# A change to a kernel

A Trainium2 kernel in raw Bass for eight cores. Each change is traced through the code before it is run; then its result is given, and at the end why.

## The inputs

From the reference program:

~~~python
kernel_name = 'mk_seq_postln_d1_jaxref_1024_58aef8'
def setup_inputs(seed: int = 0):
    np.random.seed(seed)
    _w = jnp.asarray
    def _L0_attn_setup():
        import jax, jax.numpy as jnp
        import numpy as np
        B, S, D, H = (2, 2048, 1024, 16)
        HD = D // H
        def _rope_cos_sin(seq_len, head_dim, base=10000.0):
            i = jnp.arange(head_dim // 2, dtype=jnp.float32)
            theta = base ** (-2.0 * i / head_dim)
            m = jnp.arange(seq_len, dtype=jnp.float32)
            ang = jnp.outer(m, theta)
            return (jnp.cos(ang), jnp.sin(ang))
        def _apply_rope(x, cos, sin):
            xr = x[..., 0::2]
            xi = x[..., 1::2]
            c = cos[None, :, None, :]
            s = sin[None, :, None, :]
            out_r = xr * c - xi * s
            out_i = xr * s + xi * c
            return jnp.stack([out_r, out_i], axis=-1).reshape(x.shape)
        key = jax.random.key(seed)
        ks = jax.random.split(key, 7)
        sc = 1.0 / np.sqrt(D)
        return {'x': jax.random.normal(ks[0], (B, S, D), dtype=jnp.float32), 'wq_w': jax.random.normal(ks[1], (D, D), dtype=jnp.float32) * sc, 'wq_b': jax.random.normal(ks[2], (D,), dtype=jnp.float32) * 0.01, 'wk_w': jax.random.normal(ks[3], (D, D), dtype=jnp.float32) * sc, 'wk_b': jax.random.normal(ks[4], (D,), dtype=jnp.float32) * 0.01, 'wv_w': jax.random.normal(ks[5], (D, D), dtype=jnp.float32) * sc, 'wv_b': jax.random.normal(ks[6], (D,), dtype=jnp.float32) * 0.01}
    _L0_attn_in = _L0_attn_setup()
    def _L0_ffn_setup():
        import jax, jax.numpy as jnp
        import numpy as np
        FP8_MAX = 448.0
        SCALE = 1.0
        _FP8_DTYPE = getattr(jnp, 'float8_e4m3fn', jnp.float16)
        def quantize_e4m3(t, scale):
            return jnp.clip(t / scale, -FP8_MAX, FP8_MAX).astype(_FP8_DTYPE)
        key = jax.random.key(seed)
        kx, kw = jax.random.split(key)
        B, N, C, F = (8, 4096, 1024, 1024)
        x = jax.random.normal(kx, (B, N, C), dtype=jnp.float32)
        weight = jax.random.normal(kw, (F, C), dtype=jnp.float32) * 0.02
        bias = jnp.zeros((F,), dtype=jnp.float32)
        return {'x': x, 'weight': weight, 'bias': bias}
    _L0_ffn_in = _L0_ffn_setup()
    _d = {
        "L0_attn_x": _L0_attn_in["x"],
        "L0_attn_wq_w": _L0_attn_in["wq_w"],
        "L0_attn_wq_b": _L0_attn_in["wq_b"],
        "L0_attn_wk_w": _L0_attn_in["wk_w"],
        "L0_attn_wk_b": _L0_attn_in["wk_b"],
        "L0_attn_wv_w": _L0_attn_in["wv_w"],
        "L0_attn_wv_b": _L0_attn_in["wv_b"],
        "L0_ffn_weight": _L0_ffn_in["weight"],
        "L0_ffn_bias": _L0_ffn_in["bias"],
    }
    _x0 = _d["L0_attn_x"]
    _d["L0_attn_x"] = jax.random.normal(jax.random.fold_in(jax.random.key(seed), 1), (8, 2048, 1024), dtype=_x0.dtype)
    del _x0
    return _d
~~~

## The kernel

This version passes the check below.

~~~python
import numpy as np
import ml_dtypes
import concourse.bass as bass
import concourse.mybir as mybir
from concourse.bass_utils import run_bass_kernel_spmd
from contextlib import ExitStack
F32 = mybir.dt.float32
BF16 = mybir.dt.bfloat16
F8 = mybir.dt.float8e4
AF = mybir.ActivationFunctionType
ALU = mybir.AluOpType
B, S, D, H, HD = 8, 2048, 1024, 16, 64
NT = S // 128
NC = D // 128
NP = H // 2
SHIFT = -8.0
EPS = 1e-5
SWAP = [k ^ 1 for k in range(32)]
NB = 32
NSTEP = NB * NT
SPLIT = 30
def block_of(b):
    return b // 8, (b % 8) // 2, b % 2
JOBS = []
JIDX = {}
FILL = {}
JEND = {}
MMS = {"K": 8, "Q": 8, "V": 16, "T": 4, "F": 8}
def place(job, n0, n1):
    j = len(JOBS)
    JOBS.append(job)
    JIDX[job] = j
    total = MMS[job[0]]
    lo = 0
    for n in range(n0, n1):
        hi = total * (n - n0 + 1) // (n1 - n0)
        if hi > lo:
            FILL.setdefault(n, []).append((j, lo, hi))
            lo = hi
    JEND[j] = n1 - 1
def place_run(jobs, n0, n1):
    ticks = 8 * len(jobs)
    t = 0
    for n in range(n0, n1):
        end = ticks * (n - n0 + 1) // (n1 - n0)
        while t < end:
            job, lo = jobs[t // 8], t % 8
            hi = min(8, lo + end - t)
            w = MMS[job[0]] // 8
            if lo == 0:
                JIDX[job] = len(JOBS)
                JOBS.append(job)
            j = JIDX[job]
            FILL.setdefault(n, []).append((j, lo * w, hi * w))
            t += hi - lo
            if hi == 8:
                JEND[j] = n
for _n, _jobs in ((-1, [("K", 0, 0), ("Q", 0, 0)]), (0, [("V", 0, 0), ("V", 0, 1)]), (1, [("K", 1, 0)]),
                  (2, [("Q", 1, 0), ("K", 0, 1)]), (3, [("V", 0, 2), ("V", 0, 3)]), (4, [("K", 1, 1)]),
                  (5, [("Q", 0, 1)]), (6, [("K", 0, 2)]), (7, [("V", 0, 4), ("V", 0, 5)]), (8, [("K", 1, 2)]),
                  (9, [("Q", 1, 1)]), (10, [("K", 0, 3)]), (11, [("V", 0, 6), ("V", 0, 7)]), (12, [("K", 1, 3)])):
    for _job in _jobs:
        place(_job, _n, _n + 1)
FIRST = len(JOBS)
_run = [("Q", _p, _c) for _c in (2, 3) for _p in (0, 1)]
for _g in range(1, 4):
    _run += [("K", 2 * _g, _c) for _c in range(4)] + [("Q", 2 * _g, 0)] + [("V", _g, _i) for _i in range(8)]
    _run += [("K", 2 * _g + 1, _c) for _c in range(4)] + [("Q", 2 * _g + 1, 0)]
    _run += [("Q", _p, _c) for _c in range(1, 4) for _p in (2 * _g, 2 * _g + 1)]
place_run(_run, 13, 428)
LAST_QKV = len(JOBS) - 1
GROUPS = []
BN1, Y1, BN2, OUT, RS1, RS2 = {}, {}, {}, {}, {}, {}
def at(table, n, what):
    table.setdefault(n, []).append(what)
def layernorm1(tiles, bn, rs, y):
    GROUPS.append(tuple(tiles))
    at(RS1, rs, len(GROUPS) - 1)
    for k, t in enumerate(tiles):
        at(BN1, bn + k, t)
        at(Y1, y + k, t)
def transpose(t, n):
    place(("T", t, 0), n, n + 1)
    place(("T", t, 1), n, n + 1)
def second(t, bn, rs, out):
    at(BN2, bn, t)
    at(RS2, rs, t)
    at(OUT, out, t)
for _t, _n in ((0, 418), (2, 424), (4, 450), (6, 456), (8, 481), (10, 484), (12, 498)):
    layernorm1((_t, _t + 1), _n, _n + 3, _n + 4)
transpose(0, 432)
transpose(1, 434)
_n = 436
for _t in range(6):
    place_run([("F", _t, 0), ("F", _t, 1)], _n, _n + 8)
    _n += 8
    transpose(_t + 2, _n - 1)
place_run([("F", 6, 0), ("F", 6, 1)], 484, 490)
transpose(8, 490)
place_run([("F", 7, 0), ("F", 7, 1)], 490, 495)
transpose(9, 495)
for _t, _n in ((8, 495), (9, 500), (10, 504)):
    place_run([("F", _t, 0), ("F", _t, 1)], _n, _n + (5 if _t == 8 else 4))
    transpose(_t + 2, _n + (5 if _t == 8 else 4))
place_run([("F", 11, 0), ("F", 11, 1)], 508, 512)
transpose(13, 512)
place(("F", 12, 0), 512, 513)
place(("F", 12, 1), 514, 515)
place(("F", 13, 0), 515, 516)
place(("F", 13, 1), 516, 517)
for _t in range(12):
    _n = JEND[JIDX["F", _t, 1]]
    second(_t, _n + 1, _n + 3, _n + 4)
second(12, 517, 518, 519)
second(13, 518, 519, 520)
TAIL = 14
for _t in (14, 15):
    layernorm1((_t,), 514, 515, 516)
    transpose(_t, 518)
for _k, _t in enumerate((14, 15)):
    for _c2 in range(2):
        place(("F", _t, _c2), 519 + _k, 520 + _k)
    second(_t, 521 + _k, 522 + _k, 523 + _k)
NEND = 527
EVAC = {}
for _j in range(len(JOBS)):
    at(EVAC, JEND[_j], _j)
GROUP_OF = {t: gi for gi, ts in enumerate(GROUPS) for t in ts}
def on_act(j):
    kind = JOBS[j][0]
    return (j < FIRST and kind in "KQ") or (kind == "T" and JOBS[j][1] >= TAIL and JOBS[j][2] == 1)
def in_scores(j):
    return JOBS[j][0] == "T" and JOBS[j][1] >= TAIL
BANK, BEFORE = {}, {}
_turn = [j for j in range(len(JOBS)) if not in_scores(j)]
for _k, _j in enumerate(_turn):
    BANK[_j] = _k % 2
    BEFORE[_j] = _turn[_k - 2] if _k >= 2 else None
DVE_EVACS = np.cumsum([0 if on_act(j) else 1 for j in range(len(JOBS))]).tolist()
ACT_EVACS = np.cumsum([1 if on_act(j) else 0 for j in range(len(JOBS))]).tolist()
UNITS = [j for j, job in enumerate(JOBS) if job[0] in "KQ"]
UNIT = {JOBS[j]: u for u, j in enumerate(UNITS)}
PV_AT = {}
for _n in range(NSTEP + 2):
    _b, _kt = _n // NT, _n % NT
    if _b == 0 or _kt < 2 or _kt > 4 or _n >= NSTEP:
        PV_AT[_n] = [_n - 2] if _n >= 2 else []
    else:
        PV_AT[_n] = {2: [], 3: [_n - 3], 4: [_n - 3, _n - 2]}[_kt]
NORM_AT = {16 * (b + 1) + 1: b for b in range(NB)}
NRM_READ, NRM_DONE = [], []
for _b in range(NB):
    _base = NRM_DONE[-1] if _b else 0
    NRM_READ.append(_base + (3 if _b >= SPLIT else 2))
    NRM_DONE.append(NRM_READ[-1] + 1)
NQ = 16
QUANT_AT = {70 + 20 * q: q for q in range(NQ)}
def needs(t):
    return 24 + 2 * (t // 4) + 1 if t < 12 else 30 + (t - 12) // 2
def q_read(g, hp, c):
    return 16 * (8 * g + 2 * c + hp + 1)
def build_nc():
    nc = bass.Bass("TRN2", target_bir_lowering=False)
    def hin(name, shape, dt=F32):
        return nc.dram_tensor(name, list(shape), dt, kind="ExternalInput").ap()
    x_h = hin("x", (4, 128, 4, D))
    xt_h = hin("xTc", (4, 128, NC, 512))
    wq_h = hin("wqg", (NP, 128, NC, 128))
    wk_h = hin("wkg", (NP, 128, NC, 128))
    wv_h = hin("wvg", (4, 128, NC, 256))
    wf_h = hin("wfh", (NQ, 128, 512))
    bq_h = hin("bq", (128, 8))
    bk_h = hin("bk", (128, 8))
    bv_h = hin("bvrep", (128, D))
    bf_h = hin("bfrep", (128, D))
    tab_h = hin("tab", (128, 4, 2, 512), BF16)
    eyb_h = hin("eyebf", (128, 128), BF16)
    out_h = nc.dram_tensor("out", [S, D], F32, kind="ExternalOutput").ap()
    base = 16512
    top = [base]
    def sb(name, shape, dt=F32, offset=None):
        size = int(np.prod(shape[1:])) * {F32: 4, BF16: 2, F8: 1}[dt]
        if offset is None:
            offset = top[0]
            top[0] += (size + 31) // 32 * 32
        return nc.alloc_sbuf_tensor_at(name, list(shape), dt, offset=offset)
    eyebf = sb("eyebf_s", (128, 128), BF16)
    eye8 = sb("eye8", (128, 128), F8)
    bq_s = sb("bq_s", (128, 8))
    bk_s = sb("bk_s", (128, 8))
    rc_s = sb("rc_s", (128, 8))
    bn = sb("bn", (128, 8, 12))
    mv = sb("mv", (128, 8, 2))
    lnv = sb("lnv", (128, 8))
    rstd = sb("rstd", (128, 8))
    nmr = sb("nmr", (128, 8))
    xr = sb("xr", (128, NT, D))
    xT_at = top[0]
    xT = sb("xT", (128, 4, NC, 512), BF16)
    kT = sb("kT", (128, 2, 2, S), BF16)
    qT = sb("qT", (128, 2, S), BF16)
    va = sb("va", (128, 2, NT, 260), BF16)
    tab = sb("tab_s", (128, 4, 2, 512), BF16)
    PT = sb("PT", (128, 4, 1024), BF16)
    wk = sb("wk", (128, 2, NC, 128), BF16)
    wq = sb("wq", (128, 2, NC, 128), BF16)
    wv = sb("wv", (128, NC, 256), BF16)
    wfq = sb("wfq", (128, NC, D), BF16)
    bv_s = sb("bv_s", (128, D))
    wst = sb("wst", (128, 2, 512))
    w16 = sb("w16", (128, 512))
    w8 = sb("w8", (128, 3, 512), F8)
    wd = sb("wd", (128, 512), BF16)
    on_s = sb("on_s", (128, 512))
    raw = sb("raw", (128, 2, 512), BF16)
    t1 = sb("t1", (128, 2, 512), BF16)
    t2 = sb("t2", (128, 2, 512), BF16)
    t3 = sb("t3", (128, 2, 512), BF16)
    assert top[0] <= 229344, top[0]
    bf_s = sb("bf_s", (128, D), offset=xT_at)
    zf = sb("zf", (128, 4, D), offset=xT_at + 4096)
    yq8 = sb("yq8", (128, 2, D), F8, offset=xT_at + 20480)
    yqT = sb("yqT", (128, 2, NC, 128), BF16, offset=xT_at + 22528)
    with ExitStack() as ctx:
        ps_sc = ctx.enter_context(nc.psum_tensor("ps_sc", [128, 2, 1024], F32))
        ps_pv = ctx.enter_context(nc.psum_tensor("ps_pv", [128, 2, 512], F32))
        ps_j = ctx.enter_context(nc.psum_tensor("ps_j", [128, 2, 512], F32))
        def sem(name):
            return ctx.enter_context(nc.semaphore(name))
        ld_bias, ld_eye, ld_bf, ld_wv, ld_bvr = map(sem, ("ld_bias", "ld_eye", "ld_bf", "ld_wv", "ld_bvr"))
        ld_bv0 = sem("ld_bv0")
        ld_tab = [sem("ld_tab%d" % c) for c in range(4)]
        ld_wk = [sem("ld_wk%d" % c) for c in range(2)]
        ld_wq = [sem("ld_wq%d" % c) for c in range(2)]
        ld_x0b = sem("ld_x0b")
        ld_x = [sem("ld_x%d" % c) for c in range(4)]
        ld_xr = [sem("ld_xr%d" % c) for c in range(4)]
        ld_wf = [sem("ld_wf%d" % c) for c in range(2)]
        ones_ok, eye8_ok = map(sem, ("ones_ok", "eye8_ok"))
        job_mm, dve_out, act_out = map(sem, ("job_mm", "dve_out", "act_out"))
        rope = sem("rope")
        sc_done, exp_done, pv_done, nrm = map(sem, ("sc_done", "exp_done", "pv_done", "nrm"))
        wq_dve = sem("wq_dve")
        bn1, rs1, y_ok, yq_pool, yq_dve, ybf = map(sem, ("bn1", "rs1", "y_ok", "yq_pool", "yq_dve", "ybf"))
        bn2, rs2, nm_ok, o_act = map(sem, ("bn2", "rs2", "nm_ok", "o_act"))
        st_out = [sem("st_out%d" % c) for c in range(4)]
        block = ctx.enter_context(nc.Block())
        def bank_of(j):
            if in_scores(j):
                _, t, half = JOBS[j]
                return ps_sc.ap()[:, t - TAIL, half * 512:half * 512 + 512]
            return ps_j.ap()[:, BANK[j], :]
        def evicted(e, j):
            if on_act(j):
                e.wait_ge(act_out, ACT_EVACS[j])
            else:
                e.wait_ge(dve_out, DVE_EVACS[j])
        def bank_free(e, j):
            if in_scores(j):
                e.wait_ge(exp_done, NSTEP)
            elif BEFORE[j] is not None:
                evicted(e, BEFORE[j])
        def yq_ready(e, i):
            if i < TAIL:
                e.wait_ge(yq_pool, i + 1)
            else:
                e.wait_ge(yq_dve, i - TAIL + 1)
        @block.sync
        def _(e):
            e.dma_start(out=bk_s[:], in_=bk_h).then_inc(ld_bias, 16)
            e.dma_start(out=bq_s[:], in_=bq_h).then_inc(ld_bias, 16)
            e.wait_ge(ld_wk[0], 16)
            e.dma_start(out=tab[:, 0], in_=tab_h[:, 0]).then_inc(ld_tab[0], 16)
            e.wait_ge(ld_wq[0], 16)
            e.dma_start(out=bv_s[:, 0:256], in_=bv_h[:, 0:256]).then_inc(ld_bv0, 16)
            e.wait_ge(ld_wq[1], 16)
            e.dma_start(out=tab[:, 1], in_=tab_h[:, 1]).then_inc(ld_tab[1], 16)
            e.wait_ge(ld_x[1], 16)
            e.dma_start(out=tab[:, 2], in_=tab_h[:, 2]).then_inc(ld_tab[2], 16)
            e.wait_ge(ld_x[2], 16)
            e.dma_start(out=tab[:, 3], in_=tab_h[:, 3]).then_inc(ld_tab[3], 16)
            e.wait_ge(ld_x[3], 16)
            e.dma_start(out=bv_s[:, 256:1024], in_=bv_h[:, 256:1024]).then_inc(ld_bvr, 16)
            e.dma_start(out=eyebf[:], in_=eyb_h).then_inc(ld_eye, 16)
            def load_wf(q):
                if q >= 2:
                    e.wait_ge(wq_dve, 6 * (q - 2) + 4)
                e.dma_start(out=wst[:, q % 2, :], in_=wf_h[q]).then_inc(ld_wf[q % 2], 16)
            e.wait_ge(sc_done, 40)
            load_wf(0)
            load_wf(1)
            for q in range(2, NQ):
                load_wf(q)
            e.wait_ge(job_mm, LAST_QKV + 1)
            e.dma_start(out=bf_s[:], in_=bf_h).then_inc(ld_bf, 16)
            for i in range(NT):
                e.wait_ge(o_act, i + 1)
                e.dma_start(out=out_h[i * 128:(i + 1) * 128, :], in_=zf[:, i % 4, :]).then_inc(st_out[i % 4], 16)
            for c in range(4):
                e.wait_ge(st_out[c], 64)
        @block.gpsimd
        def _(e):
            e.dma_start(out=wk[:, 0], in_=wk_h[0]).then_inc(ld_wk[0], 16)
            e.dma_start(out=xT[:, 0, 0:4], in_=xt_h[0, :, 0:4]).then_inc(ld_x[0], 16)
            e.dma_start(out=xT[:, 0, 4:8], in_=xt_h[0, :, 4:8]).then_inc(ld_x0b, 16)
            e.dma_start(out=wq[:, 0], in_=wq_h[0]).then_inc(ld_wq[0], 16)
            e.dma_start(out=wv[:], in_=wv_h[0]).then_inc(ld_wv, 16)
            e.dma_start(out=wk[:, 1], in_=wk_h[1]).then_inc(ld_wk[1], 16)
            e.dma_start(out=wq[:, 1], in_=wq_h[1]).then_inc(ld_wq[1], 16)
            e.memset(va.ap().rearrange("p b t (h d) -> p (b t h) d", d=65)[:, :, 64:65], 1.0).then_inc(ones_ok, 1)
            for c in range(1, 4):
                e.dma_start(out=xT[:, c], in_=xt_h[c]).then_inc(ld_x[c], 16)
            for c in range(4):
                e.dma_start(out=xr[:, 4 * c:4 * c + 4, :], in_=x_h[c]).then_inc(ld_xr[c], 16)
            def load_k(p):
                e.wait_ge(job_mm, JIDX["K", p - 2, 3] + 1)
                e.dma_start(out=wk[:, p % 2], in_=wk_h[p]).then_inc(ld_wk[p % 2], 16)
            def load_q(p):
                e.wait_ge(job_mm, JIDX["Q", p - 2, 3] + 1)
                e.dma_start(out=wq[:, p % 2], in_=wq_h[p]).then_inc(ld_wq[p % 2], 16)
            for g in range(1, 4):
                load_k(2 * g)
                e.wait_ge(job_mm, JIDX["V", g - 1, 7] + 1)
                e.dma_start(out=wv[:], in_=wv_h[g]).then_inc(ld_wv, 16)
                load_k(2 * g + 1)
                load_q(2 * g)
                load_q(2 * g + 1)
            for gi, ts in enumerate(GROUPS):
                for i in ts:
                    e.wait_ge(y_ok, i + 1)
                    if i < TAIL:
                        if i >= 2:
                            e.wait_ge(job_mm, JIDX["T", i - 2, 1] + 1)
                        e.tensor_copy(yq8[:, i % 2, :], xr[:, i, :], saturate=False).then_inc(yq_pool, 1)
                if gi == 0:
                    e.wait_ge(ld_bf, 16)
                for i in ts:
                    if i < TAIL:
                        e.wait_ge(yq_pool, i + 1)
                    e.tensor_add(xr[:, i, :], xr[:, i, :], bf_s[:]).then_inc(ybf, 1)
        @block.tensor
        def _(e):
            e.wait_ge(ones_ok, 1)
            def job_part(j, lo, hi):
                job = JOBS[j]
                kind, total = job[0], MMS[job[0]]
                ps = bank_of(j)
                if lo == 0:
                    bank_free(e, j)
                if kind in "KQ":
                    _, p, c = job
                    w = wk if kind == "K" else wq
                    if lo == 0:
                        e.wait_ge(ld_wk[p % 2] if kind == "K" else ld_wq[p % 2], 16 * (p // 2 + 1))
                        e.wait_ge(ld_x[c], 16)
                    for cc in range(lo, hi):
                        if c == 0 and cc == 4:
                            e.wait_ge(ld_x0b, 16)
                        i = e.matmul(ps, w[:, p % 2, cc, :], xT[:, c, cc, :],
                                     start=(cc == 0), stop=(cc == NC - 1))
                elif kind == "V":
                    _, g, v = job
                    if lo == 0:
                        e.wait_ge(ld_wv, 16 * (g + 1))
                        e.wait_ge(ld_x[v // 2], 16)
                    for m in range(lo, hi):
                        st, cc = 2 * v + m // 8, m % 8
                        i = e.matmul(ps[:, (m // 8) * 256:(m // 8 + 1) * 256],
                                     xT[:, st // 4, cc, (st % 4) * 128:(st % 4 + 1) * 128], wv[:, cc, :],
                                     start=(m == 0), stop=(m == 15), skip_group_check=True)
                elif kind == "T":
                    _, t, half = job
                    if lo == 0:
                        yq_ready(e, t)
                        e.wait_ge(eye8_ok, 1)
                    for m in range(lo, hi):
                        ct = 4 * half + m
                        i = e.matmul(ps[:, m * 128:(m + 1) * 128], yq8[:, t % 2, ct * 128:(ct + 1) * 128],
                                     eye8[:], start=True, stop=True)
                else:
                    _, t, c2 = job
                    if lo == 0:
                        evicted(e, JIDX["T", t, 0])
                        evicted(e, JIDX["T", t, 1])
                        e.wait_ge(wq_dve, 6 * NQ)
                    for cc in range(lo, hi):
                        i = e.matmul(ps, yqT[:, t % 2, cc, :], wfq[:, cc, c2 * 512:(c2 + 1) * 512],
                                     start=(cc == 0), stop=(cc == NC - 1))
                if hi == total:
                    i.then_inc(job_mm, 1)
            def scores(n):
                b, kt = n // NT, n % NT
                g, qc, hp = block_of(b)
                if n >= 2:
                    e.wait_ge(exp_done, n - 1)
                if b < SPLIT:
                    if kt == 0:
                        e.wait_ge(rope, 4 * (UNIT["Q", 2 * g + hp, qc] + 1))
                    if kt % 4 == 0 and qc == 0:
                        e.wait_ge(rope, 4 * (UNIT["K", 2 * g + hp, kt // 4] + 1))
                    for half in range(2):
                        r0 = half * 64
                        i = e.matmul(ps_sc[:, n % 2, half * 512:(half + 1) * 512],
                                     kT[r0:r0 + 64, g % 2, hp, kt * 128:(kt + 1) * 128],
                                     qT[r0:r0 + 64, hp, qc * 512:qc * 512 + 512],
                                     start=True, stop=True, tile_position=(r0, 0))
                else:
                    q0 = 1536 + 256 * (b - SPLIT)
                    if kt == 0:
                        e.wait_ge(rope, 4 * (UNIT["Q", 2 * g, qc] + 1))
                        e.wait_ge(rope, 4 * (UNIT["Q", 2 * g + 1, qc] + 1))
                    for m in range(4):
                        pr, half = m // 2, m % 2
                        r0 = half * 64
                        i = e.matmul(ps_sc[:, n % 2, half * 512 + pr * 256:half * 512 + pr * 256 + 256],
                                     kT[r0:r0 + 64, g % 2, pr, kt * 128:(kt + 1) * 128],
                                     qT[r0:r0 + 64, pr, q0:q0 + 256],
                                     start=True, stop=True, tile_position=(r0, 0))
                i.then_inc(sc_done, 1)
            def pv(n):
                b, kt = n // NT, n % NT
                g, qc, hp = block_of(b)
                e.wait_ge(exp_done, n + 1)
                if kt == 0 and b:
                    e.wait_ge(nrm, NRM_READ[b - 1])
                if kt % 2 == 0 and b % 8 == 0:
                    evicted(e, JIDX["V", g, kt // 2])
                for half in range(2):
                    for t in range(4):
                        h = 2 * (hp if b < SPLIT else t // 2) + half
                        i = e.matmul(ps_pv[:, half, t * 65:t * 65 + 65],
                                     PT[:, n % 4, half * 512 + t * 128:half * 512 + (t + 1) * 128],
                                     va[:, g % 2, kt, h * 65:h * 65 + 65],
                                     start=(kt == 0 and t == 0), stop=(kt == NT - 1 and t == 3),
                                     skip_group_check=True)
                i.then_inc(pv_done, 1)
            for n in range(-1, NEND):
                if 0 <= n < NSTEP:
                    scores(n)
                for j, lo, hi in FILL.get(n, ()):
                    job_part(j, lo, hi)
                for m in PV_AT.get(n, ()):
                    pv(m)
        @block.scalar
        def _(e):
            def rstd_of(mv_sem, mv_count, s0, k, rs_sem, rs_count):
                e.wait_ge(mv_sem, mv_count)
                e.activation(lnv[:, s0:s0 + k], mv[:, s0:s0 + k, 1], AF.Ln, bias=EPS, scale=1.0).then_inc(rs_sem, 1)
                e.wait_ge(rs_sem, rs_count + 1)
                e.activation(rstd[:, s0:s0 + k], lnv[:, s0:s0 + k], AF.Exp, bias=0.0, scale=-0.5).then_inc(rs_sem, 1)
            for n in range(-1, NEND):
                if 0 <= n < NSTEP:
                    e.wait_ge(sc_done, n + 1)
                    if n >= 4:
                        e.wait_ge(pv_done, n - 3)
                    e.activation(PT[:, n % 4, :], ps_sc[:, n % 2, :], AF.Exp,
                                 bias=SHIFT, scale=0.125).then_inc(exp_done, 1)
                for j in EVAC.get(n, ()):
                    if on_act(j):
                        e.wait_ge(job_mm, j + 1)
                        if JOBS[j][0] == "T":
                            _, t, half = JOBS[j]
                            e.wait_ge(job_mm, JIDX["F", t - 2, 1] + 1)
                            e.activation(yqT.ap()[:, t % 2, 4 * half:4 * half + 4, :],
                                         bank_of(j).rearrange("p (c t) -> p c t", t=128),
                                         AF.Copy, bias=0.0, scale=1.0).then_inc(act_out, 1)
                        else:
                            kind, p, c = JOBS[j]
                            u = UNIT[JOBS[j]]
                            if u == 0:
                                e.wait_ge(ld_bias, 32)
                            if u >= 2:
                                e.wait_ge(rope, 4 * (u - 2) + 2)
                            bias_s = bk_s if kind == "K" else bq_s
                            e.activation(raw[:, u % 2, :], bank_of(j), AF.Identity,
                                         bias=bias_s[:, p:p + 1], scale=1.0).then_inc(act_out, 1)
                for gi in RS1.get(n, ()):
                    ts = GROUPS[gi]
                    rstd_of(bn1, 3 * (ts[-1] + 1), ts[0] % 4, len(ts), rs1, 2 * gi)
                for t in RS2.get(n, ()):
                    rstd_of(bn2, 3 * (t + 1), 4 + t % 4, 1, rs2, 2 * t)
                for i in OUT.get(n, ()):
                    s = 4 + i % 4
                    e.wait_ge(nm_ok, i + 1)
                    e.activation(zf[:, i % 4, :], zf[:, i % 4, :], AF.Identity,
                                 bias=nmr[:, s:s + 1], scale=rstd[:, s:s + 1]).then_inc(o_act, 1)
        @block.vector
        def _(e):
            def evac(j):
                job = JOBS[j]
                kind = job[0]
                ps = bank_of(j)
                e.wait_ge(job_mm, j + 1)
                if kind in "KQ":
                    _, p, c = job
                    u = UNIT[job]
                    e.wait_ge(rope, 4 * (u - 2) + 2)
                    bias_s = bk_s if kind == "K" else bq_s
                    e.tensor_scalar_add(raw[:, u % 2, :], ps, bias_s[:, p:p + 1]).then_inc(dve_out, 1)
                elif kind == "V":
                    _, g, v = job
                    if g == 0:
                        e.wait_ge(ld_bv0, 16)
                    else:
                        e.wait_ge(ld_bvr, 16)
                    if g >= 2:
                        e.wait_ge(pv_done, 128 * (g - 1))
                    e.wait_ge(ones_ok, 1)
                    dst = va.ap()[:, g % 2, 2 * v:2 * v + 2, :].rearrange("p t (h d) -> p t h d", d=65)[:, :, :, 0:64]
                    bv = bv_s.ap()[:, g * 256:(g + 1) * 256].rearrange("p (o h d) -> p o h d", o=1, d=64)
                    e.tensor_add(dst, ps.rearrange("p (t h d) -> p t h d", t=2, d=64),
                                 bv.to_broadcast([128, 2, 4, 64])).then_inc(dve_out, 1)
                elif kind == "T":
                    _, t, half = job
                    if t >= 2:
                        e.wait_ge(job_mm, JIDX["F", t - 2, 1] + 1)
                    e.tensor_copy(yqT.ap()[:, t % 2, 4 * half:4 * half + 4, :],
                                  ps.rearrange("p (c t) -> p c t", t=128)).then_inc(dve_out, 1)
                else:
                    _, t, c2 = job
                    e.wait_ge(ybf, t + 1)
                    if t >= 4:
                        e.wait_ge(st_out[t % 4], 16 * (t // 4))
                    e.tensor_add(zf[:, t % 4, c2 * 512:(c2 + 1) * 512], ps,
                                 xr[:, t, c2 * 512:(c2 + 1) * 512]).then_inc(dve_out, 1)
            def rope_unit(u):
                kind, p, c = JOBS[UNITS[u]]
                g = p // 2
                evicted(e, UNITS[u])
                e.wait_ge(ld_tab[c], 16)
                if u >= 2:
                    e.wait_ge(rope, 4 * (u - 1))
                e.tensor_mul(t1[:, u % 2, :], raw[:, u % 2, :], tab[:, c, 0, :]).then_inc(rope, 1)
                e.tensor_mul(t2[:, u % 2, :], raw[:, u % 2, :], tab[:, c, 1, :]).then_inc(rope, 1)
                e.wait_ge(rope, 4 * u + 2)
                e.stream_shuffle(t3.ap()[:, u % 2, :].bitcast(F32), t2.ap()[:, u % 2, :].bitcast(F32),
                                 mask=SWAP).then_inc(rope, 1)
                e.wait_ge(rope, 4 * u + 3)
                if kind == "K":
                    if g >= 2:
                        e.wait_ge(sc_done, 128 * (g - 1))
                    dst = kT[:, g % 2, p % 2, c * 512:(c + 1) * 512]
                else:
                    if g >= 1:
                        e.wait_ge(sc_done, q_read(g - 1, p % 2, c))
                    dst = qT[:, p % 2, c * 512:(c + 1) * 512]
                e.tensor_add(dst, t1[:, u % 2, :],
                             t3[:, u % 2, :]).then_inc(rope, 1)
            def norm(b):
                g, qc, hp = block_of(b)
                k = NRM_DONE[b - 1] if b else 0
                rc = rc_s.ap().rearrange("p (h t one) -> p h t one", h=2, one=1)
                acc = ps_pv.ap()[:, :, 0:260].rearrange("p h (t d) -> p h t d", d=65)
                e.wait_ge(pv_done, (b + 1) * NT)
                if b:
                    e.wait_ge(nrm, k)
                e.reciprocal(rc, acc[:, :, :, 64:65]).then_inc(nrm, 1)
                e.wait_ge(nrm, k + 1)
                if b < SPLIT:
                    on = on_s.ap().rearrange("p (h t d) -> p h t d", h=2, t=4)
                    e.tensor_mul(on, acc[:, :, :, 0:64], rc.to_broadcast([128, 2, 4, 64])).then_inc(nrm, 1)
                    e.wait_ge(nrm, k + 2)
                    e.wait_ge(ld_xr[qc], 16)
                    c0 = (4 * g + 2 * hp) * 64
                    xsl = xr.ap()[:, qc * 4:qc * 4 + 4, c0:c0 + 128].rearrange("p t (h d) -> p h t d", h=2)
                    e.tensor_add(xsl, xsl, on).then_inc(nrm, 1)
                else:
                    on = on_s.ap().rearrange("p (q r h d) -> p h r q d", q=2, r=2, h=2)
                    for h in range(2):
                        e.tensor_mul(on[:, h], acc[:, h, :, 0:64].rearrange("p (r q) d -> p r q d", r=2),
                                     rc[:, h].rearrange("p (r q) one -> p r q one", r=2).to_broadcast(
                                         [128, 2, 2, 64])).then_inc(nrm, 1)
                    e.wait_ge(nrm, k + 3)
                    t0 = 12 + 2 * (b - SPLIT)
                    xsl = xr[:, t0:t0 + 2, g * 256:(g + 1) * 256]
                    e.tensor_add(xsl, xsl, on_s.ap().rearrange("p (q c) -> p q c", q=2)).then_inc(nrm, 1)
            def quant(q):
                w = wst[:, q % 2, :]
                k = 6 * q
                e.wait_ge(ld_wf[q % 2], 16 * (q // 2 + 1))
                if q:
                    e.wait_ge(wq_dve, k)
                e.tensor_scalar(w16[:], w, 0.0625, 28.0, ALU.mult, ALU.min).then_inc(wq_dve, 1)
                e.tensor_scalar(w8[:, 0, :], w, 1.0, -1.0, ALU.min, ALU.max, saturate=False).then_inc(wq_dve, 1)
                e.wait_ge(wq_dve, k + 1)
                e.tensor_scalar(w8[:, 1, :], w16[:], -28.0, 1.0, ALU.max, ALU.mult,
                                saturate=False).then_inc(wq_dve, 1)
                e.tensor_scalar(w8[:, 2, :], w16[:], 0.0625, -0.0625, ALU.min, ALU.max,
                                saturate=False).then_inc(wq_dve, 1)
                e.wait_ge(wq_dve, k + 4)
                e.tensor_sub(wd[:], w8[:, 1, :], w8[:, 2, :]).then_inc(wq_dve, 1)
                e.wait_ge(wq_dve, k + 5)
                e.scalar_tensor_tensor(wfq[:, q // 2, (q % 2) * 512:(q % 2 + 1) * 512], wd[:], 16.0, w8[:, 0, :],
                                       ALU.mult, ALU.add).then_inc(wq_dve, 1)
            def bn_tile(src, slot, done, count):
                e.bn_stats(bn[:, slot, 0:6], src[:, 0:512]).then_inc(done, 1)
                e.bn_stats(bn[:, slot, 6:12], src[:, 512:1024]).then_inc(done, 1)
                e.wait_ge(done, count + 2)
                e.bn_aggr(mv[:, slot, :], bn[:, slot, :]).then_inc(done, 1)
            def first_norm(i):
                s = i % 4
                e.wait_ge(rs1, 2 * (GROUP_OF[i] + 1))
                if i >= TAIL:
                    e.wait_ge(job_mm, JIDX["T", i - 2, 1] + 1)
                    e.tensor_scalar(yq8[:, i % 2, :], xr[:, i, :], mv[:, s, 0:1], rstd[:, s:s + 1],
                                    ALU.subtract, ALU.mult, saturate=False).then_inc(yq_dve, 1)
                    e.wait_ge(yq_dve, i - TAIL + 1)
                e.tensor_scalar(xr[:, i, :], xr[:, i, :], mv[:, s, 0:1], rstd[:, s:s + 1],
                                ALU.subtract, ALU.mult).then_inc(y_ok, 1)
            for n in range(-1, NEND):
                for j in EVAC.get(n, ()):
                    if not on_act(j):
                        evac(j)
                    if j in UNITS and n not in NORM_AT:
                        rope_unit(UNITS.index(j))
                if n in NORM_AT:
                    norm(NORM_AT[n])
                    for j in EVAC.get(n, ()):
                        if j in UNITS:
                            rope_unit(UNITS.index(j))
                if n == 60:
                    e.wait_ge(ld_eye, 16)
                    e.tensor_copy(eye8[:], eyebf[:], saturate=False).then_inc(eye8_ok, 1)
                if n in QUANT_AT:
                    quant(QUANT_AT[n])
                for i in BN1.get(n, ()):
                    e.wait_ge(nrm, NRM_DONE[needs(i)])
                    if i >= 4:
                        e.wait_ge(y_ok, i - 3)
                    bn_tile(xr[:, i, :], i % 4, bn1, 3 * i)
                for i in Y1.get(n, ()):
                    first_norm(i)
                for i in BN2.get(n, ()):
                    evicted(e, JIDX["F", i, 1])
                    if i >= 4:
                        e.wait_ge(o_act, i - 3)
                    bn_tile(zf[:, i % 4, :], 4 + i % 4, bn2, 3 * i)
                for i in OUT.get(n, ()):
                    s = 4 + i % 4
                    e.wait_ge(rs2, 2 * (i + 1))
                    e.scalar_tensor_tensor(nmr[:, s:s + 1], mv[:, s, 0:1], -1.0, rstd[:, s:s + 1],
                                           ALU.mult, ALU.mult).then_inc(nm_ok, 1)
    return nc
def _host_prep(L0_attn_wq_w, L0_attn_wq_b, L0_attn_wk_w, L0_attn_wk_b,
               L0_attn_wv_w, L0_attn_wv_b, L0_ffn_weight, L0_ffn_bias):
    def columns(w, width):
        a = np.asarray(w).T.reshape(NC, 128, D // width, width)
        return np.ascontiguousarray(a.transpose(2, 1, 0, 3))
    wqg = columns(L0_attn_wq_w, 128)
    wkg = columns(L0_attn_wk_w, 128)
    wvg = columns(L0_attn_wv_w, 256)
    wfT = np.asarray(L0_ffn_weight).T.reshape(NC, 128, 2, 512)
    wfh = np.ascontiguousarray(wfT.transpose(0, 2, 1, 3).reshape(NQ, 128, 512))
    bq = np.ascontiguousarray(np.asarray(L0_attn_wq_b).reshape(8, 128).T)
    bk = np.ascontiguousarray(np.asarray(L0_attn_wk_b).reshape(8, 128).T)
    bvrep = np.ascontiguousarray(np.broadcast_to(np.asarray(L0_attn_wv_b)[None, :], (128, D)))
    bfrep = np.ascontiguousarray(np.broadcast_to(np.asarray(L0_ffn_bias)[None, :], (128, D)))
    i = np.arange(HD // 2, dtype=np.float32)
    theta = (np.float32(10000.0) ** (np.float32(-2.0) * i / np.float32(HD))).astype(np.float32)
    m = np.arange(S, dtype=np.float32)
    ang = np.outer(m, theta).astype(np.float32)
    d = np.arange(128) % HD
    cos = np.cos(ang).astype(np.float32).T[d // 2].reshape(128, 4, 512)
    sign = np.where(d % 2 == 0, np.float32(1.0), np.float32(-1.0))[:, None, None]
    sin = sign * np.sin(ang).astype(np.float32).T[d // 2].reshape(128, 4, 512)
    tab = np.ascontiguousarray(np.stack([cos, sin], axis=2).astype(ml_dtypes.bfloat16))
    eyebf = np.eye(128, dtype=ml_dtypes.bfloat16)
    return dict(wqg=wqg, wkg=wkg, wvg=wvg, wfh=wfh, bq=bq, bk=bk, bvrep=bvrep, bfrep=bfrep,
                tab=tab, eyebf=eyebf)
def kernel(L0_attn_x, L0_attn_wq_w, L0_attn_wq_b, L0_attn_wk_w, L0_attn_wk_b,
           L0_attn_wv_w, L0_attn_wv_b, L0_ffn_weight, L0_ffn_bias):
    shared = _host_prep(L0_attn_wq_w, L0_attn_wq_b, L0_attn_wk_w, L0_attn_wk_b,
                        L0_attn_wv_w, L0_attn_wv_b, L0_ffn_weight, L0_ffn_bias)
    x = np.asarray(L0_attn_x, dtype=np.float32)
    nc = build_nc()
    in_maps = []
    for b in range(B):
        m = dict(shared)
        m["x"] = np.ascontiguousarray(x[b].reshape(4, 4, 128, D).transpose(0, 2, 1, 3))
        m["xTc"] = np.ascontiguousarray(x[b].reshape(4, 512, NC, 128).transpose(0, 3, 2, 1))
        in_maps.append(m)
    res = run_bass_kernel_spmd(nc, in_maps, core_ids=list(range(B)))
    out = np.stack([np.asarray(r["out"]) for r in res.results], axis=0)
    return out.astype(np.float32)
~~~

## The check

Each version is built for the chip and then run in the instruction-level simulator with its race detector on. The run must end, and the outputs must be finite and agree with the reference within bounds. A version can fail by a data race, a semaphore race, a deadlock, NaN or inf, wrong values, a read of memory that it has not written, or a refusal by the build. The simulator fills memory that was never written with NaN and refuses most reads of bytes that still belong to an earlier tile. The race detector takes semaphore waits and drains, with what follows from them, as order. Queue order serves between TensorE's matmuls and transposes, except in the row-tile case below; on another engine it does not order a compute instruction's write after an earlier compute instruction's read, whatever the distance. It also counts as data races, when nothing orders them, two engines on one PSUM bank and 32-partition quadrant, reads included; two matmuls from different row tiles of one tiling mode into one bank and quadrant; and two Pool instructions in which different Q7 cores both read or both write the same 16 partitions, the cores being counted from each operand's start partition. A wait on an engine's compute instruction covers its earlier compute instructions. Most reads of SBUF or PSUM bytes last written under another tensor's name are refused, padding included.

## Change 1, to the kernel above

~~~diff
--- before.py
+++ after.py
@@ -18,9 +18,15 @@
 SWAP = [k ^ 1 for k in range(32)]
 NB = 32
 NSTEP = NB * NT
-SPLIT = 30
+SPLIT = 28
 def block_of(b):
-    return b // 8, (b % 8) // 2, b % 2
+    if b < 16:
+        return b // 8, (b % 8) // 2, b % 2
+    if b < SPLIT:
+        return 2 + b % 4 // 2, (b - 16) // 4, b % 2
+    return 2 + b % 2, 3, (b - SPLIT) // 2
+def q_block(p, c):
+    return 8 * (p // 2) + 2 * c + p % 2 if p < 4 else 16 + 4 * c + p - 4
 JOBS = []
 JIDX = {}
 FILL = {}
@@ -63,12 +69,16 @@
         place(_job, _n, _n + 1)
 FIRST = len(JOBS)
 _run = [("Q", _p, _c) for _c in (2, 3) for _p in (0, 1)]
-for _g in range(1, 4):
+for _g in (1, 2):
     _run += [("K", 2 * _g, _c) for _c in range(4)] + [("Q", 2 * _g, 0)] + [("V", _g, _i) for _i in range(8)]
     _run += [("K", 2 * _g + 1, _c) for _c in range(4)] + [("Q", 2 * _g + 1, 0)]
-    _run += [("Q", _p, _c) for _c in range(1, 4) for _p in (2 * _g, 2 * _g + 1)]
-place_run(_run, 13, 428)
-LAST_QKV = len(JOBS) - 1
+    if _g == 1:
+        _run += [("Q", _p, _c) for _c in range(1, 4) for _p in (2, 3)]
+place_run(_run, 13, 256)
+_run = [("K", 6, _c) for _c in range(4)] + [("Q", 6, 0)] + [("V", 3, _i) for _i in range(8)]
+_run += [("K", 7, _c) for _c in range(4)] + [("Q", 7, 0)]
+place_run(_run, 256, 304)
+place_run([("Q", _p, 1) for _p in range(4, 8)], 304, 332)
 GROUPS = []
 BN1, Y1, BN2, OUT, RS1, RS2 = {}, {}, {}, {}, {}, {}
 def at(table, n, what):
@@ -86,33 +96,42 @@
     at(BN2, bn, t)
     at(RS2, rs, t)
     at(OUT, out, t)
-for _t, _n in ((0, 418), (2, 424), (4, 450), (6, 456), (8, 481), (10, 484), (12, 498)):
-    layernorm1((_t, _t + 1), _n, _n + 3, _n + 4)
-transpose(0, 432)
-transpose(1, 434)
-_n = 436
-for _t in range(6):
-    place_run([("F", _t, 0), ("F", _t, 1)], _n, _n + 8)
-    _n += 8
-    transpose(_t + 2, _n - 1)
-place_run([("F", 6, 0), ("F", 6, 1)], 484, 490)
-transpose(8, 490)
-place_run([("F", 7, 0), ("F", 7, 1)], 490, 495)
-transpose(9, 495)
-for _t, _n in ((8, 495), (9, 500), (10, 504)):
-    place_run([("F", _t, 0), ("F", _t, 1)], _n, _n + (5 if _t == 8 else 4))
-    transpose(_t + 2, _n + (5 if _t == 8 else 4))
-place_run([("F", 11, 0), ("F", 11, 1)], 508, 512)
-transpose(13, 512)
-place(("F", 12, 0), 512, 513)
-place(("F", 12, 1), 514, 515)
-place(("F", 13, 0), 515, 516)
-place(("F", 13, 1), 516, 517)
+for _t, _n in ((0, 322), (2, 330), (4, 386), (6, 396), (8, 450), (10, 458), (12, 482)):
+    layernorm1((_t, _t + 1), _n, _n + 4, _n + 5)
+def tile(t, n, a, b):
+    for half in range(2):
+        place(("T", t + 1, half), n, n + a)
+        place(("F", t, half), n + a, n + a + b)
+        n += a + b
+place(("T", 0, 0), 333, 335)
+place(("T", 0, 1), 335, 337)
+tile(0, 337, 2, 4)
+place(("Q", 4, 2), 349, 353)
+tile(1, 353, 2, 4)
+place(("Q", 5, 2), 365, 369)
+tile(2, 369, 2, 4)
+for _k, _q in enumerate((("Q", 6, 2), ("Q", 7, 2), ("Q", 4, 3), ("Q", 5, 3))):
+    place(_q, 381 + 4 * _k, 385 + 4 * _k)
+tile(3, 398, 2, 4)
+tile(4, 410, 3, 4)
+tile(5, 424, 3, 4)
+tile(6, 438, 3, 4)
+place(("Q", 6, 3), 452, 456)
+place(("Q", 7, 3), 456, 460)
+LAST_QKV = len(JOBS) - 1
+tile(7, 462, 2, 3)
+tile(8, 472, 2, 3)
+tile(9, 482, 2, 3)
+tile(10, 492, 1, 3)
+tile(11, 500, 1, 2)
+tile(12, 506, 1, 2)
+place(("F", 13, 0), 512, 513)
+place(("F", 13, 1), 514, 515)
 for _t in range(12):
     _n = JEND[JIDX["F", _t, 1]]
-    second(_t, _n + 1, _n + 3, _n + 4)
-second(12, 517, 518, 519)
-second(13, 518, 519, 520)
+    second(_t, _n + 1, _n + 4, _n + 5)
+second(12, 515, 516, 517)
+second(13, 517, 518, 519)
 TAIL = 14
 for _t in (14, 15):
     layernorm1((_t,), 514, 515, 516)
@@ -154,11 +173,9 @@
     NRM_READ.append(_base + (3 if _b >= SPLIT else 2))
     NRM_DONE.append(NRM_READ[-1] + 1)
 NQ = 16
-QUANT_AT = {70 + 20 * q: q for q in range(NQ)}
+QUANT_AT = {60 + 12 * q: q for q in range(NQ)}
 def needs(t):
-    return 24 + 2 * (t // 4) + 1 if t < 12 else 30 + (t - 12) // 2
-def q_read(g, hp, c):
-    return 16 * (8 * g + 2 * c + hp + 1)
+    return 19 + 4 * (t // 4) if t < 12 else 29 + 2 * ((t - 12) // 2)
 def build_nc():
     nc = bass.Bass("TRN2", target_bir_lowering=False)
     def hin(name, shape, dt=F32):
@@ -198,7 +215,7 @@
     xT_at = top[0]
     xT = sb("xT", (128, 4, NC, 512), BF16)
     kT = sb("kT", (128, 2, 2, S), BF16)
-    qT = sb("qT", (128, 2, S), BF16)
+    qT = sb("qT", (128, 8, 512), BF16)
     va = sb("va", (128, 2, NT, 260), BF16)
     tab = sb("tab_s", (128, 4, 2, 512), BF16)
     PT = sb("PT", (128, 4, 1024), BF16)
@@ -402,10 +419,10 @@
                         r0 = half * 64
                         i = e.matmul(ps_sc[:, n % 2, half * 512:(half + 1) * 512],
                                      kT[r0:r0 + 64, g % 2, hp, kt * 128:(kt + 1) * 128],
-                                     qT[r0:r0 + 64, hp, qc * 512:qc * 512 + 512],
+                                     qT[r0:r0 + 64, q_block(2 * g + hp, qc) % 8, :],
                                      start=True, stop=True, tile_position=(r0, 0))
                 else:
-                    q0 = 1536 + 256 * (b - SPLIT)
+                    q0 = 256 * hp
                     if kt == 0:
                         e.wait_ge(rope, 4 * (UNIT["Q", 2 * g, qc] + 1))
                         e.wait_ge(rope, 4 * (UNIT["Q", 2 * g + 1, qc] + 1))
@@ -414,7 +431,7 @@
                         r0 = half * 64
                         i = e.matmul(ps_sc[:, n % 2, half * 512 + pr * 256:half * 512 + pr * 256 + 256],
                                      kT[r0:r0 + 64, g % 2, pr, kt * 128:(kt + 1) * 128],
-                                     qT[r0:r0 + 64, pr, q0:q0 + 256],
+                                     qT[r0:r0 + 64, q_block(2 * g + pr, qc) % 8, q0:q0 + 256],
                                      start=True, stop=True, tile_position=(r0, 0))
                 i.then_inc(sc_done, 1)
             def pv(n):
@@ -423,7 +440,7 @@
                 e.wait_ge(exp_done, n + 1)
                 if kt == 0 and b:
                     e.wait_ge(nrm, NRM_READ[b - 1])
-                if kt % 2 == 0 and b % 8 == 0:
+                if kt % 2 == 0 and b in (0, 8, 16, 18):
                     evicted(e, JIDX["V", g, kt // 2])
                 for half in range(2):
                     for t in range(4):
@@ -542,8 +559,8 @@
                     dst = kT[:, g % 2, p % 2, c * 512:(c + 1) * 512]
                 else:
                     if g >= 1:
-                        e.wait_ge(sc_done, q_read(g - 1, p % 2, c))
-                    dst = qT[:, p % 2, c * 512:(c + 1) * 512]
+                        e.wait_ge(sc_done, 16 * (q_block(p, c) - 7))
+                    dst = qT[:, q_block(p, c) % 8, :]
                 e.tensor_add(dst, t1[:, u % 2, :],
                              t3[:, u % 2, :]).then_inc(rope, 1)
             def norm(b):
@@ -571,7 +588,7 @@
                                      rc[:, h].rearrange("p (r q) one -> p r q one", r=2).to_broadcast(
                                          [128, 2, 2, 64])).then_inc(nrm, 1)
                     e.wait_ge(nrm, k + 3)
-                    t0 = 12 + 2 * (b - SPLIT)
+                    t0 = 12 + 2 * hp
                     xsl = xr[:, t0:t0 + 2, g * 256:(g + 1) * 256]
                     e.tensor_add(xsl, xsl, on_s.ap().rearrange("p (q c) -> p q c", q=2)).then_inc(nrm, 1)
             def quant(q):
@@ -618,7 +635,7 @@
                     for j in EVAC.get(n, ()):
                         if j in UNITS:
                             rope_unit(UNITS.index(j))
-                if n == 60:
+                if n == 50:
                     e.wait_ge(ld_eye, 16)
                     e.tensor_copy(eye8[:], eyebf[:], saturate=False).then_inc(eye8_ok, 1)
                 if n in QUANT_AT:
~~~

### Trace

1. Hunks in order.
 - `SPLIT` 30 to 28, new `block_of`, `q_block`: order of the 32 attention blocks.
 - `_run`: group 1 and 2 jobs over steps 13 to 256, K/V of group 3 plus `("Q", 6, 0)` and `("Q", 7, 0)` over 256 to 304, `("Q", 4..7, 1)` over 304 to 332.
 - Layernorm and FFN schedule: tile 0 from 322, `tile()` places T and F jobs, Q jobs for c=2 and c=3 interleaved up to 460, `LAST_QKV` moved after `("Q", 7, 3)`.
 - `QUANT_AT` from 60 by 12; `needs` renumbered; `q_read` removed.
 - `qT` becomes (128, 8, 512), the same 8192 bytes per partition; score reads and rope writes use `q_block(...) % 8`.
 - V wait at blocks 0, 8, 16, 18; `t0 = 12 + 2 * hp`; `eye8` at step 50.
 Not touched: `wq` (two slots), `load_q`, the `xT` overlays, the `bf_s` load.

2. Block numbering. For b=16..27, `q_block(p, c)` = 16+4c+p-4. b=22: g = 2+(22%4)//2 = 3, qc = 1, hp = 0, so p=6 and q_block = 16+4+2 = 22. It agrees. For b=28..31, g alternates 2,3 and hp is 0,0,1,1; both pairs of c=3 are read, at q_blocks 28..31. The numbering closes.

3. Does a `qT` write overtake a read? A write of q_block k goes to slot k%8 after `e.wait_ge(sc_done, 16 * (q_block(p, c) - 7))`, which covers all 16 steps of block k-8. k=8 waits for 16, k=16 for 144, k=31 for 384. Group 0 fills slots 0 to 7 without a wait, the first use. The slot's old reader is block k-8 alone, since k-8 is at most 23. Closed by that wait.

4. K and V slots. `K` of g=3 waits `sc_done` 256, the end of blocks 8..15, and goes to `kT[:, 1]`. `V` of g=3 waits `pv_done` 256 for `va[:, 1]`. Group 2 occupies slot 0 and both stay live afterwards. Blocks 18 and 19 are the first for g=3 with qc=0, so `kt % 4 == 0 and qc == 0` waits for K there; V is waited for at block 18. Closes.

5. Timing of the 13 to 256 run. 46 jobs over 243 steps is about 5.3 steps each. `("Q", 4, 0)` is index 32, ending near 187; its wait for `sc_done` 144 is met. `("Q", 5, 0)` ends at 255, before block 17 at 272. Group 1's last Q, index 27, ends near 161, before block 14 at 224. Good as far as the score order goes.

6. Now the weights behind those jobs. `wq` is `(128, 2, NC, 128)`, slot p%2. The loader is `e.wait_ge(job_mm, JIDX["Q", p - 2, 3] + 1)` followed by the DMA into `wq[:, p % 2]`, with `.then_inc(ld_wq[p % 2], 16)`. For p=2: `("Q", 0, 3)` is index 2 of the run, done early. For p=4: `("Q", 2, 3)` is index 26, before `("Q", 4, 0)` at 32. Both are fine.

7. For p=6 the question is whether `("Q", 4, 3)` precedes `("Q", 6, 0)`. `("Q", 6, 0)` is the fifth of 18 jobs in 256 to 304, so its steps are about 266 to 269. `("Q", 4, 3)` comes from the `_k, _q` loop with _k=2, at `place(_q, 381 + 4 * _k, 385 + 4 * _k)`, that is 389 to 393. Its index is far higher.

8. The consumer's wait: `e.wait_ge(ld_wk[p % 2] if kind == "K" else ld_wq[p % 2], 16 * (p // 2 + 1))`, for p=6 `ld_wq[0] >= 64`. Increments to `ld_wq[0]` come from p=0, 2, 4 and 6, 16 each. After three loads it stands at 48. The fourth is issued only after `job_mm` reaches the index of `("Q", 4, 3)` plus one.

9. `job_mm` rises once per job, from TensorE, in job order. TensorE stops on its own queue at `("Q", 6, 0)` before that job's first matmul, so `job_mm` stays at that job's index. Pool waits for a larger count. TensorE waits for Pool and Pool for TensorE: a cycle that no schedule avoids. The loads before it in the g=3 trip, `load_k(6)`, `wv` for V(2,7) and `load_k(7)`, wait only on group 2 jobs that finish by 256, so Pool does arrive at `load_q(6)`.

10. Could the other engines break it? DVE evacuates only finished jobs, ScalarE follows scores, and no other line increments `ld_wq`. The score queue on TensorE sits behind the stuck wait as well, so `sc_done` stops near step 266. Nothing frees it.

11. A second cycle stands behind it. Sync loads `bf_s` after `e.wait_ge(job_mm, LAST_QKV + 1)`, now the end of `("Q", 7, 3)` at step 459. Pool holds at `if gi == 0: e.wait_ge(ld_bf, 16)` before its first `ybf`. DVE's evacuation of `("F", 0, 0)` at step 342 waits `ybf` 1. `("F", 0, 1)` takes the same `ps_j` bank two jobs later and waits for that evacuation, so TensorE could not reach `("Q", 7, 3)`.

12. The overlays also clash. `xT` chunk 2 spans bytes 16384 to 24576 from `xT_at`; `yq8` spans 20480 to 22528 and `yqT` slot 0 spans 22528 to 24576. Tile 0 is normalised at 327, while `("Q", 4, 2)` reads chunk 2 from 349. That would be a read under another name, but the run stops around step 266, so it is never reached.

13. Is anything reported before step 266? `eye8` at 50 waits `ld_eye`, which Sync issues after the x loads and which depends on nothing later. Quantisation at 60+12q waits `ld_wf`; the weight slots are released by `wq_dve` at 6(q-2)+4, and q=15 falls at 240. The first rope units for c=0..3 of group 0 write `qT` slots 2c+p, each distinct. PSUM bank turns follow `BEFORE`, unchanged. No unordered pair appears there.

14. Space: `qT` keeps its size, so `top` is as before, and operand shapes stay 512 or 256 columns, within a bank.

15. Weighing. The `wq` cycle is certain and first, at about step 266; the `bf_s` cycle is second, at 342; the overlay clash is third. The forecast is a hang on `ld_wq[0]` at `("Q", 6, 0)`.

Verdict before the run: it deadlocks (chance of passing: 2 in 100).

### Result

The version deadlocked.

~~~text
DeadlockException: Deadlock detected!
simulate(): machine quiescent with 5 timeline(s) still parked — deadlock:
  Core 0: PE waits for PL, PL waits for PE.
  Core 0: PE is stuck at I-4509 (EventSemaphore, just before kernel.py:376): ld_wq0 (Sem112) is 48 and must be >= 64. PL I-209 (DMACopy, kernel.py:337) would add 16, but comes 1 instruction after I-208, where PL is stuck.
  Core 0: PL is stuck at I-208 (EventSemaphore, just before kernel.py:337): job_mm (Sem127) is 70 and must be >= 107. PE I-4558 (Matmult, kernel.py:376) would add 1, but comes 49 instructions after I-4509, where PE is stuck; 89 more instructions would add to it.
  Core 0: DVE is stuck at I-11276 (EventSemaphore, just before kernel.py:516): job_mm (Sem127) is 70 and must be >= 71. PE I-4558 (Matmult, kernel.py:376) would add 1, but comes 49 instructions after I-4509, where PE is stuck; 89 more instructions would add to it.
  Core 0: SP is stuck at I-127 (EventSemaphore, just before kernel.py:312): job_mm (Sem127) is 70 and must be >= 126. PE I-4558 (Matmult, kernel.py:376) would add 1, but comes 49 instructions after I-4509, where PE is stuck; 89 more instructions would add to it.
  Core 0: ACT is stuck at I-9457 (EventSemaphore, just before kernel.py:473): sc_done (Sem131) is 267 and must be >= 268. PE I-4524 (Matmult, kernel.py:420) would add 1, but comes 15 instructions after I-4509, where PE is stuck; 244 more instructions would add to it.
~~~

## Trying a fix

Steps 7 to 9: PE holds at `("Q", 6, 0)`, index 70, because `ld_wq0` is 48, not 64; PL's load needs `job_mm` 107, after `("Q", 4, 3)`. Four `wq` slots with four semaphores cure this. Steps 11 and 12 require the early `bf_s` load and the moved overlays.

~~~diff
--- before.py
+++ after.py
@@ -220,10 +220,13 @@
     tab = sb("tab_s", (128, 4, 2, 512), BF16)
     PT = sb("PT", (128, 4, 1024), BF16)
+    wk_at = top[0]
     wk = sb("wk", (128, 2, NC, 128), BF16)
-    wq = sb("wq", (128, 2, NC, 128), BF16)
+    wq = sb("wq", (128, 4, NC, 128), BF16)
+    wv_at = top[0]
     wv = sb("wv", (128, NC, 256), BF16)
     wfq = sb("wfq", (128, NC, D), BF16)
     bv_s = sb("bv_s", (128, D))
     wst = sb("wst", (128, 2, 512))
+    w16_at = top[0]
     w16 = sb("w16", (128, 512))
     w8 = sb("w8", (128, 3, 512), F8)
@@ -235,8 +238,8 @@
     t3 = sb("t3", (128, 2, 512), BF16)
     assert top[0] <= 229344, top[0]
-    bf_s = sb("bf_s", (128, D), offset=xT_at)
-    zf = sb("zf", (128, 4, D), offset=xT_at + 4096)
-    yq8 = sb("yq8", (128, 2, D), F8, offset=xT_at + 20480)
-    yqT = sb("yqT", (128, 2, NC, 128), BF16, offset=xT_at + 22528)
+    bf_s = sb("bf_s", (128, D), offset=wk_at)
+    zf = sb("zf", (128, 4, D), offset=xT_at)
+    yq8 = sb("yq8", (128, 2, D), F8, offset=w16_at)
+    yqT = sb("yqT", (128, 2, NC, 128), BF16, offset=wv_at)
     with ExitStack() as ctx:
         ps_sc = ctx.enter_context(nc.psum_tensor("ps_sc", [128, 2, 1024], F32))
@@ -249,5 +252,5 @@
         ld_tab = [sem("ld_tab%d" % c) for c in range(4)]
         ld_wk = [sem("ld_wk%d" % c) for c in range(2)]
-        ld_wq = [sem("ld_wq%d" % c) for c in range(2)]
+        ld_wq = [sem("ld_wq%d" % c) for c in range(4)]
         ld_x0b = sem("ld_x0b")
         ld_x = [sem("ld_x%d" % c) for c in range(4)]
@@ -309,5 +312,5 @@
             for q in range(2, NQ):
                 load_wf(q)
-            e.wait_ge(job_mm, LAST_QKV + 1)
+            e.wait_ge(job_mm, JIDX["K", 7, 3] + 1)
             e.dma_start(out=bf_s[:], in_=bf_h).then_inc(ld_bf, 16)
             for i in range(NT):
@@ -334,6 +337,7 @@
                 e.dma_start(out=wk[:, p % 2], in_=wk_h[p]).then_inc(ld_wk[p % 2], 16)
             def load_q(p):
-                e.wait_ge(job_mm, JIDX["Q", p - 2, 3] + 1)
-                e.dma_start(out=wq[:, p % 2], in_=wq_h[p]).then_inc(ld_wq[p % 2], 16)
+                if p >= 4:
+                    e.wait_ge(job_mm, JIDX["Q", p - 4, 3] + 1)
+                e.dma_start(out=wq[:, p % 4], in_=wq_h[p]).then_inc(ld_wq[p % 4], 16)
             for g in range(1, 4):
                 load_k(2 * g)
@@ -367,12 +371,12 @@
                 if kind in "KQ":
                     _, p, c = job
-                    w = wk if kind == "K" else wq
+                    w, ld, slots = (wk, ld_wk, 2) if kind == "K" else (wq, ld_wq, 4)
                     if lo == 0:
-                        e.wait_ge(ld_wk[p % 2] if kind == "K" else ld_wq[p % 2], 16 * (p // 2 + 1))
+                        e.wait_ge(ld[p % slots], 16 * (p // slots + 1))
                         e.wait_ge(ld_x[c], 16)
                     for cc in range(lo, hi):
                         if c == 0 and cc == 4:
                             e.wait_ge(ld_x0b, 16)
-                        i = e.matmul(ps, w[:, p % 2, cc, :], xT[:, c, cc, :],
+                        i = e.matmul(ps, w[:, p % slots, cc, :], xT[:, c, cc, :],
                                      start=(cc == 0), stop=(cc == NC - 1))
                 elif kind == "V":
~~~

Loads of p=6 and p=7 now wait for `("Q", 2, 3)` and `("Q", 3, 3)`, finished before 256. The space total rises from 225152 to 229248, below 229344. `zf` covers only chunks 0 and 1, last read before 332; `bf_s`, `yqT` and `yq8` lie over buffers whose last readers precede their first writes. The main risk is a missing order between an overlay's old and new use, or a later fault hidden by the hang. Chance of passing: 84 in 100.

The patched version passed the check.

The pass confirms the cure: group 3's query weights load without the cycle, and the block order of the change stays. Nothing is over-ordered; `load_q(2)` and `load_q(3)` even lose their waits. The price is 4096 bytes, leaving 96 below 229344. `bf_s` at `wk_at` and the other overlay moves passed only together with the slots, so none is proven alone. The patched version was not run on a chip.

## Why change 1 failed

Two in-order queues that wait on each other's later increments hang; that follows from the code. Before the change, every Q job of group 2 preceded group 3's jobs, so two `wq` slots were safe. `load_q(7)` had the same cycle: it needed `("Q", 5, 3)`, index 107, before `("Q", 7, 0)`, index 83. A chip would hang too: the Trainium skill's page "Debugging Trainium Hangs" names unsatisfiable semaphore waits. That is not run.

The trace in hindsight. The forecast was right, and by the real cause. Steps 7 to 9 decided it, and they hold; step 10's estimate of the stopping point also agrees with the message.

Step 11's second cycle was never reached, but the code bears it out: `("F", 0, 1)`, index 93, shares the bank of `("F", 0, 0)`, index 91, and `("Q", 7, 3)`, index 125, comes after both. The patched version lacks it, since the `bf_s` load now waits for `("K", 7, 3)`, index 82. Step 12's overlay clash is gone from it as well: only `zf`, 16384 bytes, still lies on `xT`, over chunks 0 and 1.

To carry over. When a change reorders jobs that share rotating weight slots, compare the index of the job that frees a slot with the index of the first job that needs its next load. If the freeing job comes later in the consumer's queue, the loader and consumer wait on each other for ever.
